# A change to a kernel

A Trainium2 kernel in raw Bass. Each change is traced through the code before it is run; then its result is given, and at the end why.

## The inputs

From the reference program:

~~~python
kernel_name = 'mk_recurrent_d1_jaxref_r8_d65e1a'
~~~

The reference program's inputs, by name, type and shape:

~~~text
L0_attn_x: float32 [4, 512, 128]
L0_attn_Wq: float32 [128, 4096]
L0_attn_Wk: float32 [128, 4096]
L0_attn_Wv: float32 [128, 4096]
L0_attn_Wo: float32 [4096, 128]
L0_attn_bo: float32 [128]
L0_ffn_wqkv: float32 [2, 128, 1536]
L0_ffn_q_scale: float32 [2, 64]
L0_ffn_k_scale: float32 [2, 64]
L0_ffn_wo: float32 [2, 512, 128]
L0_ffn_ln_g: float32 [2, 128]
L0_ffn_ln_b: float32 [2, 128]
L0_ffn_w1: float32 [2, 128, 682]
L0_ffn_b1: float32 [2, 682]
L0_ffn_w2: float32 [2, 341, 128]
L0_ffn_b2: float32 [2, 128]
~~~

## The kernel

This version passes the check below. Parts that the changes do not touch are left out, as marked.

~~~python
import concourse.bass as bass
from concourse import mybir
from contextlib import ExitStack
FP32 = mybir.dt.float32
FP16 = mybir.dt.float16
I32 = mybir.dt.int32
ALU = mybir.AluOpType
ACT = mybir.ActivationFunctionType
AX_X = mybir.AxisListType.X
REDUCE_MAX = bass.bass_isa.ReduceOp.max
BATCH, SEQ, DIM = 4, 512, 128
TOKENS = BATCH * SEQ
P = 128
LH, LD = 64, 64
LSCALE = LD ** -0.5
LEPS = 1e-6
DEPTH, FH, FD, WIN = 2, 8, 64, 64
INNER = FH * FD
HID = int(DIM * 4 * 2 / 3)
QK_SCALE = 8.0
LN_EPS = 1e-5
NORM_FLOOR_SQ = 1e-24
MASKED = -1e30
RSQRT_GUESS = 0x5F3759DF + 1
CT = 64
CHUNKS = TOKENS // (2 * CT)
HALF = P // 2
QT = SEQ // P
UNITS = DEPTH * BATCH
HID_TILES = [(f * P, min(P, HID - f * P)) for f in range(-(-HID // P))]
W_TOP = 8
K_SHIFT = 2.0 ** -(W_TOP + 7 + 6)
PARTS = 2
ST = CT // PARTS
NSTEPS = CHUNKS * PARTS
WORK = max(2 * LH * ST + 2 * LH * CT, 3 * LH * LD)
LANES = 2
KEYS = WIN + P
def nth(i, per_turn, k=0):
    return i * per_turn + k + 1
def wait_alone(engine, semaphore, value):
    engine.wait_ge(semaphore, value)
    engine.nop(nofuse=True)
RSQRT_STEPS = 11
# ... lines 45 to 57 left out
def build(nc, x, wq, wk, wv, wo, bo, wqkv, q_scale, k_scale, fwo, ln_g, ln_b,
          w1, b1, w2, b2, rot, out):
    with ExitStack() as ctx:
        def sb(name, shape, dtype=FP32, scope=ctx):
            return scope.enter_context(nc.sbuf_tensor(name, shape, dtype))
        keep = {
# ... lines 64 to 69 left out
            "psum": ctx.enter_context(nc.psum_tensor("psum", [P, 8, 512], FP32)),
            "lin_w_in": ctx.enter_context(nc.semaphore("lin_w_in")),
# ... lines 72 to 80 left out
def normalise_input(nc, keep, x):
    x_tok, xn_parts, res, ident, psum = (keep[n] for n in ("x_tok", "xn_parts", "res", "ident", "psum"))
    x_by_chunk = x.rearrange("b t d -> (b t) d").rearrange("(h c s) d -> h s c d", h=2, s=CT)
    with ExitStack() as ctx:
        def sb(name, shape):
            return ctx.enter_context(nc.sbuf_tensor(name, shape, FP32))
        def sem(name):
            return ctx.enter_context(nc.semaphore(name))
# ... lines 89 to 97 left out
        def per_token(row):
            return stat[:, row, :].unsqueeze(2).broadcast_to([P, CHUNKS, DIM])
        @block.sync
        def _(sp):
            for h in range(2):
                sp.dma_start(x_tok[h * HALF:(h + 1) * HALF, :, :], x_by_chunk[h]).then_inc(x_in, 16)
        @block.gpsimd
        def _(pool):
            nc.gpsimd.memset(ident[:, :], 0.0).then_inc(ident_zero, 1)
            pool.wait_ge(ident_zero, 1)
            nc.gpsimd.affine_select(out=ident[:, :], in_=ident[:, :], compare_op=ALU.not_equal, fill=1.0,
                                    base=0, pattern=[[-1, P]], channel_multiplier=1).then_inc(ident_ready, 1)
# ... lines 110 to 129 left out
        def _(act):
            act.wait_ge(centred, 1)
            nc.scalar.activation(xsq[:, :, :], xc[:, :, :], ACT.Square).then_inc(squared, 1)
            flat = res[:, :, :].rearrange("p b t -> p (b t)")
            by_chunk = flat.rearrange("p (h c s) -> p c h s", h=2, s=CT)
            for g in range(CHUNKS // 4):
                act.wait_ge(turned, g + 1)
                src = psum[:, g, :].rearrange("p (c h s) -> p c h s", c=4, h=2)
                nc.scalar.activation(by_chunk[:, 4 * g:4 * g + 4], src, ACT.Copy).then_inc(xn_t_ready, 1)
            act.wait_ge(xn_t_ready, CHUNKS // 4)
            nc.scalar.activation(xn_parts[:, 0, :], flat, ACT.Copy).then_inc(high_ready, 1)
        @block.tensor
        def _(pe):
            pe.wait_ge(ident_ready, 1)
            pe.wait_ge(xn_ready, 1)
            for c in range(CHUNKS):
                turn = nc.tensor.transpose(psum[:, c // 4, (c % 4) * P:(c % 4 + 1) * P], xc[:, c, :], ident[:, :])
                if c % 4 == 3:
                    turn.then_inc(turned, 1)
def gate_branch(nc, keep, wqkv, q_scale, k_scale, fwo, ln_g, ln_b, w1, b1, w2, b2, rot, lin_w):
    res, gate, ident, psum = (keep[n] for n in ("res", "gate", "ident", "psum"))
    with ExitStack() as ctx:
        def sb(name, shape):
            return ctx.enter_context(nc.sbuf_tensor(name, shape, FP32))
        def sem(name):
            return ctx.enter_context(nc.semaphore(name))
# ... lines 156 to 159 left out
        VECS = 3 + 2 * len(HID_TILES)
# ... lines 161 to 214 left out
        NF = len(HID_TILES)
        VEC_DMAS = DEPTH * (2 + 3 + 2 * NF)
        W_DMAS = 2 + NF
        PAIRS_OF_SEQ = BATCH // LANES
        TILES = LANES * QT
        STEPS = 2 * TILES
        HH = FH // 2
        LANE_BANK = [2, 7]
        G_BANK = [0, 3, 5]
        A_BANK = [1, 4, 6]
        def slot_bank(s):
            return 3 + 2 * (s % 2)
        TURN_BANK = slot_bank(0)
        def heads(s):
            return slice((s % 2) * HH, (s % 2 + 1) * HH)
        @block.sync
        def _(sp):
            sp.dma_start(rot_sb[:, :, :, :, :].rearrange("p a b t d -> p (a b t d)"), rot).then_inc(tab_in, 16)
            sp.wait_ge(vec_zero, 1)
            for layer in range(DEPTH):
                for n, scale in enumerate((q_scale, k_scale)):
                    sp.dma_start(qk_gain[:, layer, n, :], scale[layer].partition_broadcast(P)).then_inc(vec_in, 16)
                for n, src in enumerate((ln_g, ln_b, b2)):
                    sp.dma_start(vec_all[:, layer, n:n + 1], src[layer].unsqueeze(1)).then_inc(vec_in, 16)
                for part in range(2):
                    for f, (f0, m) in enumerate(HID_TILES):
# ... lines 241 to 260 left out
            for n, src in enumerate(lin_w):
                sp.dma_start(raw_weights(keep, n), src).then_inc(keep["lin_w_in"], 16)
        @block.gpsimd
        def _(pool):
# ... lines 265 to 278 left out
                def rotate(g):
                    pool.wait_ge(raw_ready, nth(u, TILES, g))
                    if g:
                        pool.wait_ge(sum_ready, nth(u, TILES, g - 1))
                    for half in range(2):
                        to = slice(half * 32, half * 32 + 32)
                        of = slice(32 - half * 32, 64 - half * 32)
                        table = rot_gain[:, 1, :, g // LANES, to].unsqueeze(2).broadcast_to([P, 2, FH, 32])
                        part = nc.gpsimd.tensor_tensor(
                            qk_sin[:, :, to].rearrange("p (a h) d -> p a h d", a=2),
                            qk_raw[:, :, of].rearrange("p (a h) d -> p a h d", a=2), table, ALU.mult)
                    part.then_inc(sin_ready, 1)
                def scale(s):
                    pool.wait_ge(rsum_ready, nth(u, STEPS, s))
                    nc.gpsimd.tensor_tensor(prob[:, heads(s), WIN:], prob[:, heads(s), WIN:],
                                            s_stat[:, 3, heads(s)].unsqueeze(2).broadcast_to([P, HH, KEYS]),
                                            ALU.mult).then_inc(prob_ready, 1)
# ... lines 296 to 305 left out
        def _(act):
            act.wait_ge(consts, 8)
            def square_and_values(u, g):
                act.wait_ge(qkv_ready, nth(u, TILES, g))
                if g:
                    act.wait_ge(cos_ready, nth(u, TILES, g - 1))
                    act.wait_ge(sin_ready, nth(u, TILES, g - 1))
                    act.wait_ge(ss_ready, nth(u, TILES, g - 1))
                qk = psum[:, 0:2, :].rearrange("p a n -> p (a n)")
                nc.scalar.activation(qk_raw.rearrange("p h d -> p (h d)"), qk, ACT.Copy).then_inc(raw_ready, 1)
                nc.scalar.activation(qk_sq.rearrange("p h d -> p (h d)"), qk, ACT.Square).then_inc(sq_ready, 1)
                nc.scalar.activation(v_tok[:, g % LANES, g // LANES, :], psum[:, 2, :], ACT.Copy).then_inc(v_ready, 1)
            def keep_turned_q(u, g):
                act.wait_ge(qk_turned, nth(u, TILES, g))
                for odd in range(2):
                    rows = slice(odd * HALF, (odd + 1) * HALF)
                    last = nc.scalar.activation(q_t[rows, odd::2, :],
                                                psum[rows, TURN_BANK, :].rearrange("p (h n) -> p h n", n=P), ACT.Copy)
                last.then_inc(qt_ready, 1)
            def exponentials(u, s):
                act.wait_ge(negmax_ready, nth(u, STEPS, s))
                for h in range(heads(s).start, heads(s).stop):
                    e = nc.scalar.activation(prob[:, h, WIN:], s_mask[:, h, :], ACT.Exp,
                                             bias=s_stat[:, 0, h:h + 1],
                                             accum_out=s_stat[:, 2, h:h + 1])
                e.then_inc(exp_ready, 1)
            def keep_turned_p(u, s):
                act.wait_ge(p_turned, nth(u, STEPS, s))
                own = nc.scalar.activation(p_own[:, heads(s), :].rearrange("p h n -> p (h n)"),
                                           psum[:, slot_bank(s), :], ACT.Copy)
                if s // 2 >= LANES and s % 2:
                    own = nc.scalar.activation(p_prev[:, heads(s), :].rearrange("p h n -> p (h n)"),
                                               psum[:, slot_bank(s) + 1, :], ACT.Copy)
                own.then_inc(p_kept, 1)
            def square_centred(u, l):
                act.wait_ge(hc_ready, nth(u, LANES, l))
                nc.scalar.activation(hsq[l], hc[l], ACT.Square).then_inc(hsq_ready, 1)
            def gain_and_bias(u, l):
                act.wait_ge(hn_ready, nth(u, LANES, l))
                nc.scalar.activation(h2[l], hc[l], ACT.Identity, bias=lnb_sb[:, 0:1],
                                     scale=lng_sb[:, 0:1]).then_inc(hln_ready, 1)
            def gelu(u, l):
                for f, (f0, m) in enumerate(HID_TILES):
                    act.wait_ge(hidden_ready, nth(u, LANES * NF, l * NF + f))
                    nc.scalar.activation(ffn[l][0:m, f, :], psum[0:m, G_BANK[f], :], ACT.Gelu,
                                         bias=b1_sb[0:m, 1, f:f + 1]).then_inc(gelu_ready, 1)
# ... lines 352 to 376 left out
            for g in range(CHUNKS // 4):
                act.wait_ge(gate_turned, g + 1)
                nc.scalar.activation(gate[:, 4 * g:4 * g + 4, :].rearrange("p c n -> p (c n)"), psum[:, g, :],
                                     ACT.Copy).then_inc(gate_ready, 1)
        @block.vector
        def _(dve):
# ... lines 383 to 385 left out
            dve.wait_ge(consts, 8)
            def shift_into(dst, src):
                nc.vector.tensor_copy(dst[0:HALF, :], src[0:HALF])
                nc.vector.memset(dst[HALF:P, 0:1], 0.0)
                return nc.vector.tensor_copy(dst[HALF:P, 1:SEQ], src[HALF:P, 0:SEQ - 1])
            def sum_squares(u, g):
                dve.wait_ge(sq_ready, nth(u, TILES, g))
                nc.vector.reduce_sum(qk_stat[:, 0, :], qk_sq, AX_X).then_inc(ss_ready, 1)
            def inverse_norms(u, g):
                dve.wait_ge(ss_ready, nth(u, TILES, g))
                nc.vector.tensor_scalar(qk_stat[:, 2, :], qk_stat[:, 0, :], NORM_FLOOR_SQ, None, ALU.max) \
                    .then_inc(floor_ready, 1)
                dve.wait_ge(floor_ready, nth(u, TILES, g))
                rsqrt(nc, dve, qk_stat[:, 1, :], qk_stat[:, 2, :], qk_stat[:, 3, :], rsqrt_step,
                      (u * TILES + g) * RSQRT_STEPS)
            def cosine_part(u, g):
                dve.wait_ge(raw_ready, nth(u, TILES, g))
                table = rot_gain[:, 0, :, g // LANES, :].unsqueeze(2).broadcast_to([P, 2, FH, FD])
                nc.vector.tensor_tensor(qk_cos.rearrange("p (a h) d -> p a h d", a=2),
                                        qk_raw.rearrange("p (a h) d -> p a h d", a=2), table,
                                        ALU.mult).then_inc(cos_ready, 1)
            def add_sine_part(u, g):
                dve.wait_ge(cos_ready, nth(u, TILES, g))
                dve.wait_ge(sin_ready, nth(u, TILES, g))
                nc.vector.tensor_tensor(qk_cos, qk_cos, qk_sin, ALU.add).then_inc(sum_ready, 1)
            def normalise(u, g):
                dve.wait_ge(sum_ready, nth(u, TILES, g))
                nc.vector.tensor_tensor(qk_rot, qk_cos, qk_stat[:, 1, :].unsqueeze(2).broadcast_to([P, 2 * FH, FD]),
                                        ALU.mult).then_inc(rot_ready, 1)
            def mask_and_max(u, s):
                t = s // 2 // LANES
                dve.wait_ge(sim_ready, nth(u, STEPS, s))
                banks = psum[:, slot_bank(s):slot_bank(s) + 2, 0:2 * KEYS].rearrange("p a (h k) -> p a h k", k=KEYS)
                nc.vector.tensor_tensor(
                    s_mask[:, heads(s), :].rearrange("p (a h) k -> p a h k", h=2), banks,
                    mask[:, min(t, 1), :].unsqueeze(1).unsqueeze(1).broadcast_to([P, 2, 2, KEYS]),
                    ALU.add).then_inc(masked_ready, 1)
                dve.wait_ge(masked_ready, nth(u, STEPS, s))
                nc.vector.tensor_reduce(s_stat[:, 0, heads(s)], s_mask[:, heads(s), :], AX_X, ALU.max,
                                        negate=True).then_inc(negmax_ready, 1)
            def inverse_sums(u, s):
                dve.wait_ge(exp_ready, nth(u, STEPS, s))
                nc.vector.reciprocal(s_stat[:, 3, heads(s)], s_stat[:, 2, heads(s)]).then_inc(rsum_ready, 1)
            def keep_turned_k(u, g):
                lane, t = g % LANES, g // LANES
                dve.wait_ge(qk_turned, nth(u, TILES, g))
                nc.vector.tensor_copy(k_t[:, lane, :, WIN + t * P:WIN + (t + 1) * P],
                                      psum[:, TURN_BANK + 1, :].rearrange("p (h n) -> p h n", n=P)).then_inc(kt_ready, 1)
            def keep_prev(u, g):
                if g >= LANES:
                    s = 2 * g
                    dve.wait_ge(p_turned, nth(u, STEPS, s))
                    nc.vector.tensor_copy(p_prev[:, heads(s), :].rearrange("p h n -> p (h n)"),
                                          psum[:, slot_bank(s) + 1, :]).then_inc(prev_kept, 1)
            def keep_outputs(u, s):
                g = s // 2
                lane, t = g % LANES, g // LANES
                dve.wait_ge(pv_ready, nth(u, STEPS, s))
                pairs = slice((s % 2) * HH // 2, (s % 2 + 1) * HH // 2)
                nc.vector.tensor_copy(o_t[lane][:, pairs, t * P:(t + 1) * P],
                                      psum[:, 7, :].rearrange("p (h n) -> p h n", n=P)[:, pairs]).then_inc(ot_ready, 1)
            def add_attention(u, l, x):
                dve.wait_ge(wo_ready, nth(u, LANES, l))
                nc.vector.tensor_tensor(x, x, psum[:, LANE_BANK[l], :], ALU.add).then_inc(res_mid, 1)
                wait_alone(dve, res_mid, nth(u, LANES, l))
                shift_into(h2[l], x).then_inc(h2_ready, 1)
            def centre(u, l):
                dve.wait_ge(mean_ready, nth(u, LANES, l))
                nc.vector.tensor_tensor(hc[l], h2[l], psum[:, LANE_BANK[l], :], ALU.subtract).then_inc(hc_ready, 1)
            def inverse_deviation(u, l):
                dve.wait_ge(var_ready, nth(u, LANES, l))
                nc.vector.tensor_scalar(ln_stat[:, 0, :], psum[:, LANE_BANK[l], 0:QT], LN_EPS, None, ALU.add) \
                    .then_inc(var_kept, 1)
                dve.wait_ge(var_kept, nth(u, LANES, l))
                rsqrt(nc, dve, ln_stat[:, 1, :], ln_stat[:, 0, :], ln_stat[:, 2, :], ln_rsqrt_step,
                      (u * LANES + l) * RSQRT_STEPS)
                nc.vector.scalar_tensor_tensor(
                    out=diag[l].rearrange("p (t n) -> p t n", n=P),
                    in0=ln_stat[:, 1, :].unsqueeze(2).broadcast_to([P, QT, P]), scalar=float(DIM),
                    in1=ident[:, :].unsqueeze(1).broadcast_to([P, QT, P]), op0=ALU.mult, op1=ALU.mult) \
                    .then_inc(diag_ready, 1)
            def divide_by_deviation(u, l):
                dve.wait_ge(rstd_ready, nth(u, LANES, l))
                nc.vector.tensor_tensor(hc[l], hc[l], psum[:, LANE_BANK[l], :], ALU.mult).then_inc(hn_ready, 1)
            def apply_gate(u, l):
                for f, (f0, m) in enumerate(HID_TILES):
                    dve.wait_ge(gelu_ready, nth(u, LANES * NF, l * NF + f))
                    nc.vector.scalar_tensor_tensor(out=ffn[l][0:m, f, :], in0=psum[0:m, A_BANK[f], :],
                                                   scalar=b1_sb[0:m, 0, f:f + 1], in1=ffn[l][0:m, f, :],
                                                   op0=ALU.add, op1=ALU.mult).then_inc(ffn_ready, 1)
            def add_feed_forward(u, l, x):
                dve.wait_ge(w2_ready, nth(u, LANES, l))
                nc.vector.scalar_tensor_tensor(out=x, in0=psum[:, LANE_BANK[l], :], scalar=b2_sb[:, 0:1],
                                               in1=x, op0=ALU.add, op1=ALU.add).then_inc(unit_done, 1)
# ... lines 480 to 541 left out
        def _(pe):
            pe.wait_ge(consts, 8)
            def project(u, g):
                lane, t = g % LANES, g // LANES
                if g < LANES:
                    pe.wait_ge(h_ready, nth(u, LANES, lane))
                if g:
                    pe.wait_ge(sq_ready, nth(u, TILES, g - 1))
                    pe.wait_ge(v_ready, nth(u, TILES, g - 1))
                for n in range(3):
                    last = nc.tensor.matmul(psum[:, n, :], h_t[:, lane, t * P:(t + 1) * P],
                                            wqkv_sb[:, n * INNER:(n + 1) * INNER], start=True, stop=True)
                last.then_inc(qkv_ready, 1)
            def turn_qk(u, g):
                pe.wait_ge(rot_ready, nth(u, TILES, g))
                for n in range(2):
                    for pair in range(FH // 2):
                        pairs = qk_rot[:, n * FH + 2 * pair:n * FH + 2 * pair + 2, :]
                        last = nc.tensor.transpose(psum[:, TURN_BANK + n, pair * P:(pair + 1) * P],
                                                   pairs.rearrange("p h d -> p (h d)"), ident[:, :])
                last.then_inc(qk_turned, 1)
            def turned_p_kept(u, s):
                pe.wait_ge(p_kept, nth(u, STEPS, s))
                if s // 2 >= LANES and s % 2 == 0:
                    pe.wait_ge(prev_kept, nth(u, TILES - LANES, s // 2 - LANES))
# ... lines 567 to 579 left out
            def turn_probabilities(u, s):
                pe.wait_ge(prob_ready, nth(u, STEPS, s))
                for n in range(HH):
                    h = (s % 2) * HH + n
                    last = nc.tensor.transpose(psum[:, slot_bank(s), n * P:(n + 1) * P], prob[:, h, P:2 * P], ident[:, :])
                    if s // 2 >= LANES:
                        last = nc.tensor.transpose(psum[:, slot_bank(s) + 1, n * P:(n + 1) * P], prob[:, h, 0:P],
                                                   ident[:, :])
                last.then_inc(p_turned, 1)
            def times_values(u, s):
# ... lines 590 to 594 left out
                for n in range(HH):
                    h = (s % 2) * HH + n
                    o = psum[(h % 2) * HALF:(h % 2 + 1) * HALF, 7, (h // 2) * P:(h // 2 + 1) * P]
                    last = nc.tensor.matmul(o, v_tok[:, lane, t, h * FD:(h + 1) * FD], p_own[:, h, :],
                                            start=True, stop=(t == 0))
# ... lines 600 to 603 left out
            def project_attention(u, l, layer):
                if l == 0:
                    pe.wait_ge(w_in, nth(layer, W_DMAS * 16, W_DMAS * 16 - 1))
                pe.wait_ge(ot_ready, nth(u, STEPS, 2 * (TILES - LANES + l) + 1))
                for pair in range(FH // 2):
                    last = nc.tensor.matmul(psum[:, LANE_BANK[l], :], fwo_sb[:, pair, :], o_t[l][:, pair, :],
                                            start=(pair == 0), stop=(pair == FH // 2 - 1))
                last.then_inc(wo_ready, 1)
            def average(of, ready, done, l):
                pe.wait_ge(*ready)
                nc.tensor.matmul(psum[:, LANE_BANK[l], :], mean_w[:, :], of[l], start=True, stop=True).then_inc(done, 1)
            def variance(u, l):
                pe.wait_ge(hsq_ready, nth(u, LANES, l))
                for t in range(QT):
                    last = nc.tensor.matmul(psum[:, LANE_BANK[l], t:t + 1], hsq[l][:, t * P:(t + 1) * P],
                                            mean_w[:, 0:1], start=True, stop=True)
                last.then_inc(var_ready, 1)
            def hidden(u, l):
                pe.wait_ge(hln_ready, nth(u, LANES, l))
                for f, (f0, m) in enumerate(HID_TILES):
                    if l:
                        pe.wait_ge(ffn_ready, nth(u, LANES * NF, (l - 1) * NF + f))
                    nc.tensor.matmul(psum[0:m, G_BANK[f], :], w1_sb[:, HID + f0:HID + f0 + m], h2[l],
                                     start=True, stop=True)
                    nc.tensor.matmul(psum[0:m, A_BANK[f], :], w1_sb[:, f0:f0 + m], h2[l],
                                     start=True, stop=True).then_inc(hidden_ready, 1)
            def project_hidden(u, l):
                for f, (f0, m) in enumerate(HID_TILES):
                    pe.wait_ge(ffn_ready, nth(u, LANES * NF, l * NF + f))
                    last = nc.tensor.matmul(psum[:, LANE_BANK[l], :], w2_sb[0:m, f, :], ffn[l][0:m, f, :],
                                            start=(f == 0), stop=(f == NF - 1))
                last.then_inc(w2_ready, 1)
# ... lines 636 to 675 left out
def raw_weights(keep, n):
    return keep["work"][:, n * LH * LD:(n + 1) * LH * LD]
def split_weights(nc, keep):
    peak, w_parts, scale = keep["peak"], keep["w_parts"], keep["scale"]
    with ExitStack() as ctx:
        def sem(name):
            return ctx.enter_context(nc.semaphore(name))
# ... lines 683 to 693 left out
            for k, step in enumerate(steps):
                step().then_inc(scale_step, 1)
                dve.wait_ge(scale_step, k + 1)
            dve.nop().then_inc(scale_ready, 1)
            nc.vector.tensor_tensor(scale[:, 0, 1:2], scale[:, 0, 0:1], scale[:, 1, 0:1], ALU.mult) \
                .then_inc(scale_step, 1)
            dve.wait_ge(scale_step, 5)
            nc.vector.tensor_scalar(scale[:, 0, 2:3], scale[:, 0, 1:2], LEPS / LSCALE * K_SHIFT, None, ALU.mult)
            for k, n in enumerate((1, 2, 0)):
                dve.wait_ge(high_ready, k + 1)
                nc.vector.scalar_tensor_tensor(out=w_parts[:, n, 1, :], in0=raw_weights(keep, n),
                                               scalar=scale[:, n, 0:1], in1=w_parts[:, n, 0, :],
                                               op0=ALU.mult, op1=ALU.subtract)
        @block.scalar
        def _(act):
            act.wait_ge(scale_ready, 1)
            for n in (1, 2, 0):
                nc.scalar.activation(w_parts[:, n, 0, :], raw_weights(keep, n), ACT.Identity,
                                     scale=scale[:, n, 0:1]).then_inc(high_ready, 1)
def linear_branch(nc, keep, wo, bo, out):
    x_tok, xn_parts, gate, psum = (keep[n] for n in ("x_tok", "xn_parts", "gate", "psum"))
    w_parts, scale, work = keep["w_parts"], keep["scale"], keep["work"]
    PAIRS = LH // 2
    PROJ_GROUP = 1024 // (2 * ST)
    OUT_GROUP = 1024 // P
    NG = PAIRS // PROJ_GROUP
    NT = ST // OUT_GROUP
    SLOTS = 4
    HIGH, LOW = 0, 1
    PASSES = [(HIGH, HIGH), (HIGH, LOW), (LOW, HIGH)]
    USES = [("q", 0), ("q", 1), ("sum", 0), ("v", 0), ("out", 0), ("v", 1), ("out", 1), ("k", 0),
            ("out", 2), ("k", 1), ("out", 3), ("y", 0)]
    assert len(USES) % SLOTS == 0 and NG == 2 and NT == 4
    PER = {"k": NG, "v": NG, "sum": 1, "q": NG, "out": NT}
    AHEAD = {"k": 2, "v": 1, "sum": 1, "q": 1, "out": 0}
    def happens(kind, turn):
        if kind == "y":
            return turn % PARTS == 0 and turn >= PARTS
        return 0 <= turn + AHEAD[kind] < NSTEPS
    with ExitStack() as ctx:
        def sb(name, shape, dtype=FP32):
            return ctx.enter_context(nc.sbuf_tensor(name, shape, dtype))
        def sem(name):
            return ctx.enter_context(nc.semaphore(name))
        q_f = work[:, 0:ST * LH].rearrange("p (s i) -> p s i", i=LH)
        v_f = work[:, ST * LH:ST * 2 * LH].rearrange("p (s j) -> p s j", j=LH)
        o_s = work[:, ST * 2 * LH:ST * 2 * LH + 2 * PAIRS * P].rearrange("p (b j t) -> p b j t", b=2, t=P)
        wo_sb = sb("wo_sb", [P, PAIRS, DIM])
        bo_sb = sb("bo_sb", [P, DIM])
        pair_sum = sb("pair_sum", [P, 2, HALF])
        x_s = sb("x_s", [P, 4, 2, 2, ST], FP16)
        k_acc = sb("k_acc", [P, PROJ_GROUP, 2 * ST])
        k_heads = sb("k_heads", [P, 2 * ST])
        k_sum = sb("k_sum", [P, ST])
        q_parts = sb("q_parts", [P, 2, 2, ST, 2, LH], FP16)
        v_parts = sb("v_parts", [P, 2, 2, ST, LH + 2], FP16)
        denom = sb("denom", [P, 2, 2, OUT_GROUP])
        y_sb = sb("y_sb", [P, DIM])
        y_step = sb("y_step", [P, 2, DIM])
        wo_in, consts = sem("lin_wo_in"), sem("lin_consts")
        x_ready = sem("x_ready")
        filled = {kind: sem(f"{kind}_filled") for kind in PER}
        read = {kind: sem(f"{kind}_read") for kind in PER}
        k_heads_ready = sem("k_heads_ready")
        q_scaled, q_high, q_low_a, q_low_b, v_high, v_low = (
            sem("q_scaled"), sem("q_high"), sem("q_low_a"), sem("q_low_b"), sem("v_high"), sem("v_low"))
        wo_scaled = sem("wo_scaled")
        denom_ready, recip_ready = sem("denom_ready"), sem("recip_ready")
        y_filled, y_ready, y_used, y_chain = sem("y_filled"), sem("y_ready"), sem("y_used"), sem("y_chain")
        o_ready, stored = sem("o_ready"), sem("stored")
        block = ctx.enter_context(nc.Block())
        def slot(kind, g):
            first = 2 * (USES.index((kind, g)) % SLOTS)
            width = 2 * ST if kind in ("q", "k", "v") else P
            return psum[:, first:first + 2, :].rearrange("p a (n c) -> p (a n) c", c=width)
        def heads_of(buffer, g):
            return buffer.rearrange("p s (a n) -> p s a n", a=2)[:, :, :, g * PROJ_GROUP:(g + 1) * PROJ_GROUP]
        def low_q_operands(buf, g, half):
            rows = slice(half * HALF, (half + 1) * HALF)
            return (heads_of(q_parts[rows, buf, LOW, :, half, :], g), heads_of(q_f[rows], g),
                    heads_of(q_parts[rows, buf, HIGH, :, half, :], g))
        def known(r, k):
            return 4 * (r if isinstance(r, int) else 1) + k
        @block.sync
        def _(sp):
            rows = wo.rearrange("(ia ib ja jb) n -> jb ib ia ja n", ia=LH // 2, ib=2, ja=LH // 2, jb=2)
            for jb in range(2):
                for ib in range(2):
                    p0 = jb * HALF + ib * 32
                    sp.dma_start(wo_sb[p0:p0 + 32, :, :], rows[jb, ib]).then_inc(wo_in, 16)
            sp.dma_start(bo_sb[:, :], bo.partition_broadcast(P)).then_inc(wo_in, 16)
            out_by_chunk = out.rearrange("b t d -> (b t) d").rearrange("(h c s) d -> h c s d", h=2, s=CT)
            with sp.Fori(0, CHUNKS) as c:
                sp.wait_ge(o_ready, c + 1)
                for h in range(2):
                    sp.dma_start(out_by_chunk[h, c], x_tok[h * HALF:(h + 1) * HALF, c, :]).then_inc(stored, 16)
            sp.wait_ge(stored, CHUNKS * 2 * 16)
        @block.gpsimd
        def _(pool):
            by_chunk = xn_parts[:, :, :].rearrange("p a (h c e s) -> p a c e h s", h=2, c=CHUNKS, e=PARTS)
            def take_tokens(c, k):
                for part in (HIGH, LOW):
                    last = nc.gpsimd.tensor_copy(x_s[:, k % 4, part], by_chunk[:, part, c, k % PARTS])
                last.then_inc(x_ready, 1)
            for m in range(3):
                take_tokens(m // PARTS, m)
            nc.gpsimd.memset(pair_sum[:, :, :], 0.0).then_inc(consts, 1)
            nc.gpsimd.memset(v_parts[:, :, HIGH, :, LH:LH + 1], 1.0).then_inc(consts, 1)
            nc.gpsimd.memset(v_parts[:, :, LOW, :, LH:LH + 1], 0.0).then_inc(consts, 1)
            pool.wait_ge(consts, 3)
            for k, base in enumerate((0, -HALF)):
                nc.gpsimd.affine_select(out=pair_sum[:, :, :], in_=pair_sum[:, :, :], compare_op=ALU.not_equal,
                                        fill=1.0, base=base, pattern=[[0, 2], [-1, HALF]],
                                        channel_multiplier=1).then_inc(consts, 1)
                pool.wait_ge(consts, 4 + k)
            for half in range(2):
                for buf in range(2):
                    for part in (HIGH, LOW):
                        zeros = q_parts[half * HALF:(half + 1) * HALF, buf, part, :, 1 - half, :]
                        nc.gpsimd.memset(zeros, 0.0).then_inc(consts, 1)
                pool.wait_ge(consts, 3 + 2 + 4 * (half + 1))
            pool.nop().then_inc(y_used, 1)
            def lows(n, buf):
                for g in range(NG):
                    wait_alone(pool, q_high, nth(n, 2 * NG, 2 * g + 1))
                    nc.gpsimd.tensor_tensor(*low_q_operands(buf, g, 1), ALU.subtract).then_inc(q_low_b, 1)
                    wait_alone(pool, q_low_b, nth(n, NG, g))
                for g in range(NG):
                    pool.wait_ge(v_high, nth(n, NG, g))
                    nc.gpsimd.tensor_tensor(heads_of(v_parts[:, buf, LOW, :, 0:LH], g), heads_of(v_f, g),
                                            heads_of(v_parts[:, buf, HIGH, :, 0:LH], g), ALU.subtract) \
                        .then_inc(v_low, 1)
            def finish(c):
                pool.wait_ge(y_ready, c + 1)
                nc.gpsimd.tensor_tensor(y_step[:, 0, :], y_sb[:, :], bo_sb[:, :], ALU.add).then_inc(y_chain, 1)
                pool.wait_ge(y_chain, nth(c, 2))
                pool.nop().then_inc(y_used, 1)
                nc.gpsimd.tensor_tensor(y_step[:, 1, :], y_step[:, 0, :], gate[:, c, :], ALU.mult).then_inc(y_chain, 1)
                pool.wait_ge(y_chain, nth(c, 2, 1))
                nc.gpsimd.tensor_tensor(x_tok[:, c, :], y_step[:, 1, :], x_tok[:, c, :], ALU.add).then_inc(o_ready, 1)
            lows(0, 0)
            pool.wait_ge(wo_in, 5 * 16)
            def turn(r, k):
                n = known(r, k)
                if n + 3 < NSTEPS:
                    if n >= 1:
                        wait_alone(pool, filled["v"], nth(4 * r + k - 1, NG, NG - 1))
                    take_tokens(2 * r + (k + 3) // PARTS, k + 3)
                    wait_alone(pool, x_ready, 4 * r + k + 4)
                if n % PARTS and n > PARTS:
                    finish(2 * r + k // PARTS - 1)
                    wait_alone(pool, o_ready, 2 * r + k // PARTS)
                if n + 1 < NSTEPS:
                    lows(4 * r + k + 1, (k + 1) % 2)
            turn(0, 0)
            turn(0, 1)
            with pool.Fori(0, NSTEPS // 4 - 2) as r:
                for k in range(2, 6):
                    turn(r, k)
            for n in range(NSTEPS - 6, NSTEPS):
                turn((n - 2) // 4, (n - 2) % 4 + 2)
            finish(CHUNKS - 1)
        @block.scalar
        def _(act):
            act.wait_ge(wo_in, 5 * 16)
            nc.scalar.activation(wo_sb[:, :, :], wo_sb[:, :, :], ACT.Identity, scale=scale[:, 2, 3:4]) \
                .then_inc(wo_scaled, 1)
            def take(kind, n, buffer, function):
                for g in range(NG):
                    act.wait_ge(filled[kind], nth(n, NG, g))
                    for half in range(2):
                        for par in range(2):
                            src = slot(kind, g)[par * HALF:(par + 1) * HALF, :, half * ST:(half + 1) * ST]
                            i0 = par * PAIRS + g * PROJ_GROUP
                            dst = buffer[half * HALF:(half + 1) * HALF, :, i0:i0 + PROJ_GROUP]
                            last = nc.scalar.activation(dst.rearrange("p s i -> p i s"), src, function)
                    last.then_inc(read[kind], 1)
            def prepare(n, buf, first, used_out):
                if not first:
                    act.wait_ge(q_low_a, nth(n - 1, NG, NG - 1))
                    act.wait_ge(q_low_b, nth(n - 1, NG, NG - 1))
                take("q", n, q_f, ACT.Relu)
                if not first:
                    act.wait_ge(v_low, nth(n - 1, NG, NG - 1))
                take("v", n, v_f, ACT.Copy)
                if used_out is not None:
                    act.wait_ge(filled["out"], used_out)
                for g in range(NG):
                    act.wait_ge(q_scaled, nth(n, NG, g))
                    for half in range(2):
                        rows = slice(half * HALF, (half + 1) * HALF)
                        nc.scalar.activation(heads_of(q_parts[rows, buf, HIGH, :, half, :], g), heads_of(q_f[rows], g),
                                             ACT.Copy).then_inc(q_high, 1)
                for g in range(NG):
                    act.wait_ge(read["v"], nth(n, NG, g))
                    nc.scalar.activation(heads_of(v_parts[:, buf, HIGH, :, 0:LH], g), heads_of(v_f, g),
                                         ACT.Copy).then_inc(v_high, 1)
            def take_y(c):
                act.wait_ge(y_filled, c + 2)
                act.wait_ge(y_used, c + 1)
                nc.scalar.activation(y_sb[:, :], slot("y", 0)[:, 0, :], ACT.Copy).then_inc(y_ready, 1)
            def turn(r, k):
                n = known(r, k)
                if n % PARTS and n > PARTS:
                    take_y(2 * r + k // PARTS - 1)
                if n + 1 < NSTEPS:
                    step = 4 * r + k + 1
                    prepare(step, (k + 1) % 2, False, nth(step - 2, NT, NT - 1) if n >= 1 else None)
            prepare(0, 0, True, None)
            turn(0, 0)
            turn(0, 1)
            with act.Fori(0, NSTEPS // 4 - 1) as r:
                for k in range(2, 6):
                    turn(r, k)
            for k in range(2, 4):
                turn(NSTEPS // 4 - 1, k)
            take_y(CHUNKS - 1)
        @block.vector
        def _(dve):
            def sum_k(n, g):
                dve.wait_ge(filled["k"], nth(n, NG, g))
                if g == 0:
                    nc.vector.tensor_scalar(k_acc[:, :, :], slot("k", g), 0.0, None, ALU.max).then_inc(read["k"], 1)
                else:
                    dve.wait_ge(read["k"], nth(n, NG, g - 1))
                    nc.vector.scalar_tensor_tensor(out=k_acc[:, :, :], in0=slot("k", g), scalar=0.0,
                                                   in1=k_acc[:, :, :], op0=ALU.max, op1=ALU.add) \
                        .then_inc(read["k"], 1)
            def sum_pairs(n):
                dve.wait_ge(read["k"], nth(n, NG, NG - 1))
                nc.vector.reduce_sum(k_heads[:, :], k_acc[:, :, :].rearrange("p n t -> p t n"), AX_X) \
                    .then_inc(k_heads_ready, 1)
            def scale_q(n):
                dve.wait_ge(filled["sum"], n + 1)
                for half in range(2):
                    rows = slice(half * HALF, (half + 1) * HALF)
                    last = nc.vector.tensor_scalar(k_sum[rows, :], slot("sum", 0)[rows, 0, half * ST:(half + 1) * ST],
                                                   K_SHIFT, None, ALU.mult)
                last.then_inc(read["sum"], 1)
                dve.wait_ge(read["sum"], n + 1)
                for g in range(NG):
                    dve.wait_ge(read["q"], nth(n, NG, g))
                    of_group = heads_of(q_f, g)
                    nc.vector.tensor_tensor(of_group, of_group, k_sum[:, :].unsqueeze(2).unsqueeze(3)
                                            .broadcast_to([P, ST, 2, PROJ_GROUP]), ALU.mult).then_inc(q_scaled, 1)
            def low_q(n, buf, g):
                dve.wait_ge(q_high, nth(n, 2 * NG, 2 * g))
                nc.vector.tensor_tensor(*low_q_operands(buf, g, 0), ALU.subtract).then_inc(q_low_a, 1)
            def add_eps(n, g):
                dve.wait_ge(filled["out"], nth(n, NT, g))
                nc.vector.tensor_scalar(denom[:, g % 2, 0, :], slot("out", g)[:, :, LH], scale[:, 0, 2:3], None,
                                        ALU.add).then_inc(denom_ready, 1)
            def take_out(n, c, k, g, y_used_count):
                add_eps(n, g)
                dve.wait_ge(denom_ready, nth(n, NT, g))
                nc.vector.reciprocal(denom[:, g % 2, 1, :], denom[:, g % 2, 0, :]).then_inc(recip_ready, 1)
                if y_used_count is not None:
                    dve.wait_ge(y_filled, y_used_count)
                dve.wait_ge(recip_ready, nth(n, NT, g))
                for half in range(2):
                    for par in range(2):
                        rows = slice(half * HALF, (half + 1) * HALF)
                        s0 = half * CT + (k % PARTS) * ST + g * OUT_GROUP
                        dst = o_s[par * HALF:(par + 1) * HALF, c % 2, :, s0:s0 + OUT_GROUP]
                        last = nc.vector.tensor_tensor(
                            dst.rearrange("p j s -> p s j"), slot("out", g)[rows, :, par * PAIRS:(par + 1) * PAIRS],
                            denom[rows, g % 2, 1, :].unsqueeze(2).broadcast_to([HALF, OUT_GROUP, PAIRS]), ALU.mult)
                last.then_inc(read["out"], 1)
            def turn(r, k):
                n = known(r, k)
                step, buf = 4 * r + k, (k + 1) % 2
                y_count = 2 * r + k // PARTS if k % PARTS == 0 and n >= 2 * PARTS else None
                def outs(g):
                    take_out(step, k // PARTS, k, g, y_count if g == 0 else None)
                if n + 1 < NSTEPS:
                    scale_q(step + 1)
                outs(0)
                if n + 1 < NSTEPS:
                    low_q(step + 1, buf, 0)
                outs(1)
                if n + 2 < NSTEPS:
                    sum_k(step + 2, 0)
                if n + 1 < NSTEPS:
                    low_q(step + 1, buf, 1)
                outs(2)
                if n + 2 < NSTEPS:
                    sum_k(step + 2, 1)
                    sum_pairs(step + 2)
                outs(3)
            for n in range(2):
                for g in range(NG):
                    sum_k(n, g)
                sum_pairs(n)
                if n == 0:
                    scale_q(0)
                    for g in range(NG):
                        low_q(0, 0, g)
            turn(0, 0)
            turn(0, 1)
            with dve.Fori(0, NSTEPS // 4 - 1) as r:
                for k in range(2, 6):
                    turn(r, k)
            for k in range(2, 4):
                turn(NSTEPS // 4 - 1, k)
        @block.tensor
        def _(pe):
            weights = {"q": 0, "k": 1, "v": 2}
            pe.nop().then_inc(y_filled, 1)
            def slot_free(kind, g, r, k):
                turn, i = known(r, k), USES.index((kind, g))
                place = turn * len(USES) + i - SLOTS
                while place >= -2 * len(USES):
                    before, j = USES[place % len(USES)]
                    at = place // len(USES)
                    if happens(before, at):
                        break
                    place -= SLOTS
                else:
# ... lines 1012 to 1015 left out
                else:
                    pe.wait_ge(read[before], nth(moved + AHEAD[before], PER[before], j))
            def project_group(kind, g, r, k):
                slot_free(kind, g, r, k)
                step = 4 * r + k + AHEAD[kind]
                if g == 0:
                    pe.wait_ge(x_ready, step + 1)
                tokens = x_s[:, (k + AHEAD[kind]) % 4]
                for n in range(PROJ_GROUP):
                    cols = slice((g * PROJ_GROUP + n) * P, (g * PROJ_GROUP + n + 1) * P)
                    for i, (a, b) in enumerate(PASSES):
                        last = nc.tensor.matmul(slot(kind, g)[:, n, :], w_parts[:, weights[kind], a, cols],
                                                tokens[:, b].rearrange("p h s -> p (h s)"),
                                                start=(i == 0), stop=(i == len(PASSES) - 1))
                last.then_inc(filled[kind], 1)
            def out_group(g, r, k):
                slot_free("out", g, r, k)
                for n in range(OUT_GROUP):
                    for i, (a, b) in enumerate(PASSES):
                        last = nc.tensor.matmul(slot("out", g)[:, n, 0:LH + 1],
                                                q_parts[:, k % 2, a, g * OUT_GROUP + n].rearrange("p h i -> p (h i)"),
                                                v_parts[:, k % 2, b, g * OUT_GROUP + n, 0:LH + 1],
                                                start=(i == 0), stop=(i == len(PASSES) - 1))
                last.then_inc(filled["out"], 1)
            def project_out(r, k):
                slot_free("y", 0, r, k)
                pe.wait_ge(read["out"], nth(4 * r + k - 1, NT, NT - 1))
                for n in range(PAIRS):
                    last = nc.tensor.matmul(slot("y", 0)[:, 0, :], o_s[:, (k // PARTS - 1) % 2, n, :], wo_sb[:, n, :],
                                            start=(n == 0), stop=(n == PAIRS - 1))
                last.then_inc(y_filled, 1)
            def turn(r, k):
                n = known(r, k)
                for kind, g in USES:
                    if not happens(kind, n):
                        continue
                    if kind == "sum":
                        slot_free("sum", 0, r, k)
                        pe.wait_ge(k_heads_ready, 4 * r + k + 2)
                        nc.tensor.matmul(slot("sum", 0)[:, 0, 0:2 * ST], pair_sum[:, :, :].rearrange("p a d -> p (a d)"),
                                         k_heads[:, :], start=True, stop=True).then_inc(filled["sum"], 1)
                    elif kind == "y":
                        project_out(r, k)
                    elif kind == "out":
                        if g == 0:
                            pe.wait_ge(q_low_a, nth(4 * r + k, NG, NG - 1))
                            pe.wait_ge(q_low_b, nth(4 * r + k, NG, NG - 1))
                            pe.wait_ge(v_low, nth(4 * r + k, NG, NG - 1))
                        out_group(g, r, k)
                    else:
                        project_group(kind, g, r, k)
            pe.wait_ge(consts, 3 + 2 + 8)
            turn(0, -2)
# ... lines 1069 to 1071 left out
            turn(0, 1)
            with pe.Fori(0, NSTEPS // 4 - 1) as r:
                for k in range(2, 6):
                    turn(r, k)
            for k in range(2, 5):
                turn(NSTEPS // 4 - 1, k)
def rotary_tables():
    import numpy as np
    f32 = np.float32
    half = np.arange(0, FD, 2, dtype=f32)
    inv_freq = (f32(1.0) / np.power(f32(10000.0), half / f32(FD), dtype=f32)).astype(f32)
    t = np.arange(SEQ, dtype=f32)
    freqs = t[:, None] * inv_freq[None, :]
    freqs = np.concatenate([freqs, freqs], axis=-1)
    base = (half + f32(0.4 * FD)) / f32(1.4 * FD)
    power = (t - SEQ // 2) / f32(WIN // 2)
    scale = np.power(base[None, :], power[:, None], dtype=f32)
# ... lines 1089 to 1095 left out
_INS = ["L0_attn_x", "L0_attn_Wq", "L0_attn_Wk", "L0_attn_Wv", "L0_attn_Wo", "L0_attn_bo",
        "L0_ffn_wqkv", "L0_ffn_q_scale", "L0_ffn_k_scale", "L0_ffn_wo", "L0_ffn_ln_g", "L0_ffn_ln_b",
        "L0_ffn_w1", "L0_ffn_b1", "L0_ffn_w2", "L0_ffn_b2"]
def kernel(**inputs):
# ... lines 1100 to 1105 left out
    for name in _INS:
        a = _np.ascontiguousarray(inputs[name])
        arrays[f"in_{name}"] = a
        args.append(nc.dram_tensor(f"in_{name}", a.shape, _mybir.dt.from_np(a.dtype), kind="ExternalInput").ap())
    tables = rotary_tables()
    arrays["rotary"] = tables
    args.append(nc.dram_tensor("rotary", tables.shape, _mybir.dt.float32, kind="ExternalInput").ap())
    args.append(nc.dram_tensor("out_0", (BATCH, SEQ, DIM), _mybir.dt.float32, kind="ExternalOutput").ap())
# ... lines 1114 to 1117 left out
~~~

## The check

Each version is built for the chip and then run in the instruction-level simulator with its race detector on. The run must end, and the outputs must be finite and agree with the reference within bounds. A version can fail by a data race, a semaphore race, a deadlock, NaN or inf, wrong values, a read of memory that it has not written, or a refusal by the build. The simulator fills memory that was never written with NaN and refuses most reads of bytes that still belong to an earlier tile.

## Change 1, to the kernel above

~~~diff
--- before.py
+++ after.py
@@ -721,8 +721,8 @@
     SLOTS = 4
     HIGH, LOW = 0, 1
     PASSES = [(HIGH, HIGH), (HIGH, LOW), (LOW, HIGH)]
-    USES = [("q", 0), ("q", 1), ("sum", 0), ("v", 0), ("out", 0), ("v", 1), ("out", 1), ("k", 0),
-            ("out", 2), ("k", 1), ("out", 3), ("y", 0)]
+    USES = [("q", 0), ("q", 1), ("sum", 0), ("out", 0), ("v", 0), ("out", 1), ("v", 1), ("out", 2),
+            ("k", 0), ("out", 3), ("k", 1), ("y", 0)]
     assert len(USES) % SLOTS == 0 and NG == 2 and NT == 4
     PER = {"k": NG, "v": NG, "sum": 1, "q": NG, "out": NT}
     AHEAD = {"k": 2, "v": 1, "sum": 1, "q": 1, "out": 0}
@@ -858,36 +858,45 @@
             act.wait_ge(wo_in, 5 * 16)
             nc.scalar.activation(wo_sb[:, :, :], wo_sb[:, :, :], ACT.Identity, scale=scale[:, 2, 3:4]) \
                 .then_inc(wo_scaled, 1)
-            def take(kind, n, buffer, function):
-                for g in range(NG):
-                    act.wait_ge(filled[kind], nth(n, NG, g))
-                    for half in range(2):
-                        for par in range(2):
-                            src = slot(kind, g)[par * HALF:(par + 1) * HALF, :, half * ST:(half + 1) * ST]
-                            i0 = par * PAIRS + g * PROJ_GROUP
-                            dst = buffer[half * HALF:(half + 1) * HALF, :, i0:i0 + PROJ_GROUP]
-                            last = nc.scalar.activation(dst.rearrange("p s i -> p i s"), src, function)
-                    last.then_inc(read[kind], 1)
-            def prepare(n, buf, first, used_out):
-                if not first:
+            def take(kind, n, g, buffer, function):
+                act.wait_ge(filled[kind], nth(n, NG, g))
+                for half in range(2):
+                    for par in range(2):
+                        src = slot(kind, g)[par * HALF:(par + 1) * HALF, :, half * ST:(half + 1) * ST]
+                        i0 = par * PAIRS + g * PROJ_GROUP
+                        dst = buffer[half * HALF:(half + 1) * HALF, :, i0:i0 + PROJ_GROUP]
+                        last = nc.scalar.activation(dst.rearrange("p s i -> p i s"), src, function)
+                last.then_inc(read[kind], 1)
+            def take_q(n, g, first):
+                if g == 0 and not first:
                     act.wait_ge(q_low_a, nth(n - 1, NG, NG - 1))
                     act.wait_ge(q_low_b, nth(n - 1, NG, NG - 1))
-                take("q", n, q_f, ACT.Relu)
-                if not first:
+                take("q", n, g, q_f, ACT.Relu)
+            def take_v(n, g, first):
+                if g == 0 and not first:
                     act.wait_ge(v_low, nth(n - 1, NG, NG - 1))
-                take("v", n, v_f, ACT.Copy)
+                take("v", n, g, v_f, ACT.Copy)
+            def high_q(n, g, buf):
+                act.wait_ge(q_scaled, nth(n, NG, g))
+                for half in range(2):
+                    rows = slice(half * HALF, (half + 1) * HALF)
+                    nc.scalar.activation(heads_of(q_parts[rows, buf, HIGH, :, half, :], g), heads_of(q_f[rows], g),
+                                         ACT.Copy).then_inc(q_high, 1)
+            def high_v(n, g, buf):
+                act.wait_ge(read["v"], nth(n, NG, g))
+                nc.scalar.activation(heads_of(v_parts[:, buf, HIGH, :, 0:LH], g), heads_of(v_f, g),
+                                     ACT.Copy).then_inc(v_high, 1)
+            def prepare(n, buf, first, used_out):
+                take_q(n, 0, first)
+                take_q(n, 1, first)
+                take_v(n, 0, first)
+                take_v(n, 1, first)
                 if used_out is not None:
                     act.wait_ge(filled["out"], used_out)
-                for g in range(NG):
-                    act.wait_ge(q_scaled, nth(n, NG, g))
-                    for half in range(2):
-                        rows = slice(half * HALF, (half + 1) * HALF)
-                        nc.scalar.activation(heads_of(q_parts[rows, buf, HIGH, :, half, :], g), heads_of(q_f[rows], g),
-                                             ACT.Copy).then_inc(q_high, 1)
-                for g in range(NG):
-                    act.wait_ge(read["v"], nth(n, NG, g))
-                    nc.scalar.activation(heads_of(v_parts[:, buf, HIGH, :, 0:LH], g), heads_of(v_f, g),
-                                         ACT.Copy).then_inc(v_high, 1)
+                high_q(n, 0, buf)
+                high_q(n, 1, buf)
+                high_v(n, 0, buf)
+                high_v(n, 1, buf)
             def take_y(c):
                 act.wait_ge(y_filled, c + 2)
                 act.wait_ge(y_used, c + 1)
@@ -968,9 +977,9 @@
                 if n + 1 < NSTEPS:
                     scale_q(step + 1)
                 outs(0)
+                outs(1)
                 if n + 1 < NSTEPS:
                     low_q(step + 1, buf, 0)
-                outs(1)
                 if n + 2 < NSTEPS:
                     sum_k(step + 2, 0)
                 if n + 1 < NSTEPS:
@@ -978,6 +987,7 @@
                 outs(2)
                 if n + 2 < NSTEPS:
                     sum_k(step + 2, 1)
+                if n + 2 < NSTEPS:
                     sum_pairs(step + 2)
                 outs(3)
             for n in range(2):
~~~

### Trace

1. Hunks in order.
- Hunk 1 permutes `USES`. `slot()` takes `USES.index(...) % 4`, so PSUM bank pairs change, as do the PE order inside `turn` and the predecessor each `slot_free` finds.
- Hunk 2 splits the ACT `take` and `prepare` into `take_q`, `take_v`, `high_q` and `high_v`. It touches `q_f`, `v_f`, `q_parts`, `v_parts`, `filled`, `read`, `q_high`, `v_high`.
- Hunk 3 moves DVE `outs(1)` ahead of `low_q(step + 1, buf, 0)`.
- Hunk 4 puts `sum_pairs` under a second, identical `if`.

2. New slots. Slot 0 (banks 0-1): q0, v0, k0. Slot 1 (banks 2-3): q1, out1, out3. Slot 2 (banks 4-5): sum, v1, k1. Slot 3 (banks 6-7): out0, out2, y. PE order in a turn is q0, q1, sum, out0, v0, out1, v1, out2, k0, out3, k1, y. There are 12 entries, so the assert holds, and `place - SLOTS` always lands on the same slot.

3. Does hunk 2 alter the ACT stream? `prepare` emits q0, q1, v0, v1, the `filled["out"]` wait, both `high_q`, then both `high_v`. The `g == 0 and not first` waits on `q_low_a`/`q_low_b` come before the first q take, and the `v_low` wait before the first v take. Every increment remains on the same instruction. The stream is the same as before, apart from the slot addresses. Hunk 4 changes nothing either.

4. Middle turn, n=10, predecessors by arithmetic.
- q0: index 0-4 gives k0 of turn 9. q1: out3 of turn 9. sum: k1 of turn 9.
- out0: y of turn 9, which is odd and does not happen, so the walk goes on to out2 of turn 9. At n=11 it finds y of turn 10, which happens.
- v0: q0. out1: q1. v1: sum. out2: out0. k0: v0. out3: out1. k1: v1. y: out2, all in the same turn.

The wait printed is `pe.wait_ge(read[before], nth(moved + AHEAD[before], PER[before], j))`. Each `read` count is incremented in g order by a single engine: q and v by ACT, k, sum and out by DVE. A threshold therefore names one particular read. The branch for y and the computation of `moved` lie in the lines left out of `slot_free`. The predecessor y is still one turn back and still met on odd turns, where formerly v0 met it.

5. Could the order form a cycle? Turn n, with all engines through turn n-1.
- PE q0, q1 and sum need `sum_k(n+1, *)`, `outs(3)` and `sum_pairs(n+1)` from DVE turn n-1. These are finished.
- out0 needs `q_low_a`, `q_low_b` and `v_low` of step n, which come from turn n-1 on DVE and Pool. On odd n it also needs y read, and ACT `take_y` is first in ACT's turn. That `take_y` needs `y_filled` from the end of PE turn n-1 and `y_used` from an earlier `finish`.
- v0 and out1 need ACT's takes of q0 and q1, which need only `filled["q"]` and the low parts of step n.
- v1 needs `read["sum"]`, incremented inside `scale_q(n+1)` before that function waits for `read["q"]`.

No edge points backwards so far.

6. The suspicious move is DVE holding `low_q(n+1, 0)` until `outs(1)` is done. Does anything before out1 depend on `low_q(n+1, 0)`? out1 on PE follows q0, q1, sum, out0 and v0, and waits for read q1. All of that is supplied by ACT takes and the previous turn.

After it, `low_q(n+1, 0)` waits on `q_high`. ACT reaches that after taking v0 and v1 and after `filled["out"]` of step n-1. v1 on PE follows out1, whose slot ACT's q1 read has released, and waits only for `read["sum"]`. ACT therefore advances without needing `low_q`. It closes.

7. Remaining DVE waits.
- `sum_k(n+2, 0)` needs k0 on PE, which stands behind out2; out2 waits for read out0, done by `outs(0)`. k0 itself waits for read v0 from ACT.
- `low_q(n+1, 1)` needs the third `q_high` of step n+1, already in ACT's stream. `outs(2)` needs out2, already issued before k0.
- `sum_k(n+2, 1)` needs k1 behind out3; out3 needs read out1, which `outs(1)` has done. k1 needs read v1 from ACT.
- `outs(3)` follows. y needs read out2, which DVE gives before asking for k1, and PE issues k1 before y.

8. First trips. Turn -2: k0 (slot 0) and k1 (slot 2) find no happening predecessor.

Turn -1: q0 finds k0 of -2, q1 finds none, sum finds k1 of -2 with `k_heads_ready` 1. v0 finds q0, v1 finds sum, k0 and k1 find v0 and v1. DVE runs `sum_k(0, *)`, `sum_pairs(0)`, `scale_q(0)`, which frees sum so that v1 can run. ACT `prepare(0)` then reaches `high_q`, and DVE does `low_q(0)` and `sum_k(1, *)`. It proceeds. Part of the PE startup is left out.

Turn 0: q1 walks back to q1 of turn -1. out0 finds nothing on slot 3, because its first use in this phase is here. The block entered after the earlier phase ends is partly left out, but banks 6-7 were also entered without a predecessor by v0 of turn -1 under the former table.

9. Loop representative: `known` gives 6 to 9 for k=2 to 5. Real turn 2 maps to 6: its out0 rejects y at 5 and takes out2. Real turn 3 maps to 7 and takes y at 6, standing for real turn 2, the first real y. The last loop trip r=6 covers turns 26-29, where k of step 31 still happens. The classification matches.

10. Tail. NSTEPS is 32. Turn 30 has q, sum, v, out and y, no k. Turn 31 has only outs: out0 waits for y of turn 30, and ACT `turn(7, 3)` begins with `take_y(14)`. That needs `y_used` 15, which `finish(13)` supplies (the initial nop plus 14). out1 skips q1 of turn 31, which does not happen, and takes out3 of turn 30. Turn 32 has only y: it walks to out2 of turn 31, plus the full `read["out"]` wait. `take_y(15)` follows.

11. Do buffer guards survive the reorder?
- `x_s`: Pool overwrites slot (n-1)%4 after `filled["v"]` of step n-1, group 1. Both q groups still precede v1 on PE, and k of that step ran a turn earlier; the Trainium skill says matmuls complete in program order.
- `k_heads`: `sum_pairs(n+2)` follows `scale_q(n+1)`, which waited for `filled["sum"]`.
- `q_parts` and `v_parts`: ACT waits for all four outs of step n-1 before writing the same buffer; DVE and Pool lows follow `q_high`/`v_high`.
- `o_s`: `outs(0)` waits for `y_filled`, at n=4 a count of 2, the y of turn 2 that read buffer 0.
- `denom[g % 2]`: `outs(1)` now directly follows `outs(0)` but uses the other half; `denom_ready` and `recip_ready` still separate each write from its read.

12. PSUM collisions: the Trainium skill says two engines in one bank and quadrant at once raise an error. Every handover of a bank pair goes through a `read` wait from step 4, and slots have disjoint banks. Each matmul group opens with a start and finishes before the next in its bank, so moving slots does not disturb accumulation.

13. Weighing: no cycle, unguarded buffer or new operand form appears. The riskiest access is out0 writing banks 6-7 after y; it rests on `slot_free` finding y, whose wait is left out but was used by v0 for the same turn distance. The riskiest order is `outs(1)` before `low_q`, closed by `dve.wait_ge(filled["out"], nth(n, NT, g))` needing nothing from that `low_q`. The forecast is a pass.

Verdict before the run: it passes the check (chance of passing: 90 in 100).

### Result

The version passed the check.

## Why change 1 passed

A near version failed with a data race:

~~~text
RaceCondition: Serialization hazard (Pool instruction with Q7 core 4 reading SBUF partitions 64-79 then Pool instruction with Q7 core 0 reading SBUF partitions 64-79): the earlier instruction is Pool instruction #393 and engine Pool is only synchronized with Pool instructions through #391 when the current instruction issues; two Q7 cores both reading, or both writing, the same 16 SBUF partitions at the same time can corrupt data and hang the Pool engine (seen on trn2 hardware). Make the Pool engine wait for the earlier instruction's completion before it issues the current one.
Earlier instruction:
[cut]
~~~

From that version to this one:

~~~diff
--- before.py
+++ after.py
@@ -722,6 +722,6 @@
     HIGH, LOW = 0, 1
     PASSES = [(HIGH, HIGH), (HIGH, LOW), (LOW, HIGH)]
-    USES = [("q", 0), ("q", 1), ("sum", 0), ("v", 0), ("out", 0), ("v", 1), ("out", 1), ("k", 0),
-            ("out", 2), ("k", 1), ("out", 3), ("y", 0)]
+    USES = [("q", 0), ("q", 1), ("sum", 0), ("out", 0), ("v", 0), ("out", 1), ("v", 1), ("out", 2),
+            ("k", 0), ("out", 3), ("k", 1), ("y", 0)]
     assert len(USES) % SLOTS == 0 and NG == 2 and NT == 4
     PER = {"k": NG, "v": NG, "sum": 1, "q": NG, "out": NT}
@@ -890,10 +890,10 @@
                 take_q(n, 0, first)
                 take_q(n, 1, first)
+                take_v(n, 0, first)
+                take_v(n, 1, first)
                 if used_out is not None:
                     act.wait_ge(filled["out"], used_out)
                 high_q(n, 0, buf)
                 high_q(n, 1, buf)
-                take_v(n, 0, first)
-                take_v(n, 1, first)
                 high_v(n, 0, buf)
                 high_v(n, 1, buf)
@@ -978,7 +978,7 @@
                     scale_q(step + 1)
                 outs(0)
+                outs(1)
                 if n + 1 < NSTEPS:
                     low_q(step + 1, buf, 0)
-                outs(1)
                 if n + 2 < NSTEPS:
                     sum_k(step + 2, 0)
~~~

The place most easily broken is Pool's passage from `lows(30)` to `lows(31)`. `lows` ends with full-width `v_low` subtracts on which Pool does not itself wait. The next `lows` opens with `low_q_operands(buf, g, 1)`, whose operands start at partition 64.

In most turns `take_tokens` or `finish`, each followed by `wait_alone`, stands between them. At n=30 neither runs: `n + 3 < NSTEPS` is false and n is even. Only `wait_alone(pool, q_high, ...)` remains.

Here `prepare` calls `take_v(n, 0, first)` before `high_q`, so ACT passes `act.wait_ge(v_low, nth(n - 1, NG, NG - 1))` first. `q_high` of step 31 therefore implies that the `v_low` work of step 30 has completed.

The near version called `take_v` after `high_q`, so `q_high` said nothing about it. Its message fits: core 4 reads partitions 64-79 in an instruction starting at 0, and core 0 reads them in one starting at 64. #393 is likely the last `v_low` subtract of step 30; the message does not name the pair. The rule comes from the message: two Q7 cores must not both read the same 16 partitions without a completion wait between.

On a chip. No chip run of this version is shown, and a pass in the simulator leaves that open.

The trace in hindsight. The forecast was right, but the deciding protection was not identified. Step 3 came closest: it showed the ACT stream unchanged, including the `v_low` wait before `high_q`, without seeing that this wait orders Pool against itself. No step compared neighbouring Pool instructions by start partition, and step 13 ranked out0 after y as riskiest.

Step 12 is false in "Every handover of a bank pair goes through a `read` wait": `read` is built from `PER`, which has no "y", and turn 0's out0 has no predecessor by step 8's own count.

Step 8 is false where it says that banks 6-7 were entered without a predecessor by v0 of turn -1 under the former table: there `("k", 0)` had index 7, also slot 3, so that v0 found k0 of turn -2, and it was this k0 that had no predecessor.

Steps 4, 8 and 13 lean on left-out `slot_free` lines. The result settles, for the simulator, the doubts about the y handover, the startup of banks 6-7 and a possible cycle.

To carry over. When ACT work is reordered around an increment that Pool waits for, check whether that increment was also carrying completion of Pool's own earlier instruction, especially on tail turns where a full-width Pool read is followed by one starting at partition 64.
